# AdaLN-modulated linear attention block followed by top-2 mixture of experts

A Trainium2 kernel in raw Bass, and a series of changes to it. Each change is traced through the code, then its result is given.

The kernel runs eight batches through normalisation, linear attention with a short convolution, routing and a grouped expert MLP whose tokens are scattered to `x_sort` and gathered back from `o_sort`. Every engine walks the same tick order through `schedule`, so stages of different batches overlap, and counting semaphores order the queues. Attention products rotate through three PSUM banks; `bank_free` makes the Tensor queue wait until the use three places earlier in `ORDER` has been read. Each batch has 23 expert tiles, handled as 12 pairs and 6 groups, with weights in the `wbuf` ring and activations in the `xg`, `xs_t`, `hid` and `o_s` rings. The Vector queue's `comb` stages sum the gathered expert rows into `u`, and `fin` and `store` finish the batch.

## The inputs

The reference program's inputs, by name, type and shape:

~~~text
L0_attn_hidden_states: float32 [8, 1024, 128]
L0_attn_Wq: float32 [128, 128]
L0_attn_Wk: float32 [128, 128]
L0_attn_Wv: float32 [128, 128]
L0_attn_Wg: float32 [128, 128]
L0_attn_Wo: float32 [128, 128]
L0_attn_lepe_w: float32 [128, 1, 5]
L0_attn_lepe_b: float32 [128]
L0_ffn_Wg: float32 [128, 8]
L0_ffn_bg: float32 [8]
L0_ffn_W1: float32 [8, 128, 256]
L0_ffn_b1: float32 [8, 256]
L0_ffn_W2: float32 [8, 256, 128]
L0_ffn_b2: float32 [8, 128]
L0_c: float32 [8, 128]
L0_wmod: float32 [128, 768]
~~~

## The kernel

This version passes the check below. Parts that the changes do not touch are left out, as marked.

~~~python
from contextlib import ExitStack
import concourse.bass as bass
from concourse import mybir
F32 = mybir.dt.float32
F32R = mybir.dt.float32r
U32 = mybir.dt.uint32
I32 = mybir.dt.int32
ALU = mybir.AluOpType
ACT = mybir.ActivationFunctionType
AX_X = mybir.AxisListType.X
P = 128
B, S, D = 8, 1024, 128
HEADS, DK = 8, 16
TAPS = 5
PAD = TAPS // 2
E, HID = 8, 256
HH = HID // P
J = S // P
CH = 2
CT = S // CH
JC = CT // P
TOP = 2
TILES = (TOP * S + E * (P - 1)) // P
ROWS = TILES * P
GROUP = 4
GROUPS = -(-TILES // GROUP)
PAIRS = -(-TILES // 2)
WCOLS = 2 * HID + HH
TEMP = 5.0
EPS_GATE = 1e-9
EPS_LN = 1e-5
FAR = -3e38
BEGIN = [0, 164, 323, 482, 646, 807, 968, 1130]
BEGIN_EXPERTS = [0, 161, 323, 484, 646, 809, 991, 1151]
AT = {"load": -117, "zero": -35, "stat1_0": -84, "stat1_1": -76, "pow1": -55, "app1_0": -44, "app1_1": -37,
# ... lines 36 to 54 left out
EXPERTS = ("w", "xg", "xsT", "l1", "l2", "oev", "ost", "gat", "b2", "comb", "fin", "store")
BY_TICK = sorted((at + (BEGIN_EXPERTS if name.partition("_")[0] in EXPERTS else BEGIN)[b], b, k, name)
                 for k, (name, at) in enumerate(AT.items()) for b in range(B))
def schedule(stage):
    for _, b, _, name in BY_TICK:
        kind, _, n = name.partition("_")
        stage(b, kind, int(n) if n else 0)
USES = {"qkv": lambda n: [f"qkv_{2 * n}", f"qkv_{2 * n + 1}"], "vT": lambda n: ["vT_0", "vT_1"],
# ... lines 63 to 66 left out
BANKS = 3
ORDER = []
schedule(lambda b, kind, n: ORDER.extend((use, b) for use in USES[kind](n)) if kind in USES else None)
PLACE = {use: k for k, use in enumerate(ORDER)}
def owner_before(use, b):
    k = PLACE[use, b] - BANKS
    return ORDER[k] if k >= 0 else None
def adaln_moe_kernel(nc, x, wqkvg, wo, wmod, c_t, lepe, w_route, b_route, w_all, b2, rope, consts, out):
    with ExitStack() as ctx:
        def sb(name, shape, dt=F32):
            return ctx.enter_context(nc.sbuf_tensor(name, shape, dt))
        def ps(name, shape):
            return ctx.enter_context(nc.psum_tensor(name, shape, F32))
        def sem(name):
            return ctx.enter_context(nc.semaphore(name))
        def dram(name, shape):
            return nc.dram_tensor(name, shape, F32, kind="Internal").ap()
        LAG = 5
        SORTS = 4
        wmod_f = sb("wmod_f", [P, 6 * D])
        wqkvg_f = sb("wqkvg_f", [P, 4 * D])
        wo_f = sb("wo_f", [P, D])
        cond, silu = sb("cond", [P, B]), sb("silu", [P, B])
# ... lines 90 to 99 left out
        before, every = sb("before", [P, P], F32R), sb("every", [P, P], F32R)
        zero = sb("zero", [P, GROUP * D])
        minus_half = sb("minus_half", [P, J])
        var_eps = [sb(f"var_eps{i}", [P, J]) for i in range(2)]
# ... lines 104 to 113 left out
        xn = sb("xn", [P, J, D])
        h1 = [sb(f"h1_{i}", [P, S]) for i in range(2)]
        qk_cos = [sb(f"qk_cos{i}", [P, 2, 2 * D]) for i in range(2)]
        qk_sin = [sb(f"qk_sin{i}", [P, 2, 2 * D]) for i in range(2)]
# ... lines 118 to 131 left out
            "below", "th", "one_minus", "inv_minus", "root", "power"))
        top, key_top = sb("top", [P, J]), sb("key_top", [P, J])
        hot = sb("hot", [P, TOP, J * E])
        chosen = sb("chosen", [P, (J + 1) * E], F32R)
        z, total = sb("z", [P, J]), sb("total", [P, J])
        picked = sb("picked", [P, TOP, J * E])
        gates = sb("gates", [P, J, E])
        gates_t = [sb(f"gates_t{i}", [J * E, P]) for i in range(LAG)]
        gate2 = [sb(f"gate2_{i}", [P, TOP, J]) for i in range(LAG)]
        over = sb("over", [P, E, E])
        n_tiles, base, ends = sb("n_tiles", [P, E]), sb("base", [P, E]), sb("ends", [P, E])
        place = sb("place", [P, J * E])
        slots = [sb(f"slots{i}", [P, TOP * J], U32) for i in range(LAG)]
        past = sb("past", [1, TILES, E - 1])
        owner = [sb(f"owner{i}", [1, TILES], I32) for i in range(LAG)]
        x_sort = [dram(f"x_sort{i}", (ROWS, D)) for i in range(SORTS)]
        o_sort = [dram(f"o_sort{i}", (ROWS, D)) for i in range(2)]
        W_RING, XG_RING, XS_RING, HID_RING, O_RING = 8, 3, 2, 2, 2
        wbuf = [sb(f"wbuf{i}", [P, WCOLS]) for i in range(W_RING)]
        xg = [sb(f"xg{i}", [P, GROUP, D]) for i in range(XG_RING)]
        xs_t = [sb(f"xs_t{i}", [P, GROUP * P]) for i in range(XS_RING)]
        hid = [sb(f"hid{i}", [P, 2, HH, P]) for i in range(HID_RING)]
        o_s = [sb(f"o_s{i}", [P, GROUP, D]) for i in range(O_RING)]
        og = sb("og", [P, TOP, J, D])
        u = sb("u", [P, J, D])
        y = [sb(f"y{i}", [P, JC, D]) for i in range(CH)]
        bank = [ps(f"bank{i}", [P, 512]) for i in range(BANKS)]
        ps_x = ps("ps_x", [P, GROUP * P])
        ps_hid = [ps(f"ps_hid{i}", [P, 2, HH, P]) for i in range(2)]
        ps_o = ps("ps_o", [P, GROUP, D])
        ps_z = ps("ps_z", [P, 512])
        s_w = {k: sem(f"s_w_{k}") for k in ("mod", "attn", "ident", "small")}
        s_set, s_silu = sem("s_set"), sem("s_silu")
        s_mod_ps, s_mod, s_chain = sem("s_mod_ps"), sem("s_mod"), sem("s_chain")
        s_gab_dram, s_gab, s_wog = sem("s_gab_dram"), sem("s_gab"), sem("s_wog")
# ... lines 167 to 171 left out
        s_xn, s_xT, s_h1 = sem("s_xn"), sem("s_xT"), sem("s_h1")
        s_qkv, s_rot, s_v, s_qk = sem("s_qkv"), sem("s_rot"), sem("s_v"), sem("s_qk")
        s_vT, s_vt, s_kv, s_kvs = sem("s_vT"), sem("s_vt"), sem("s_kv"), sem("s_kvs")
        s_qT, s_qt, s_den, s_rden = sem("s_qT"), sem("s_qt"), sem("s_den"), sem("s_rden")
        s_dens, s_rx, s_rT, s_nm = sem("s_dens"), sem("s_rx"), sem("s_rT"), sem("s_nm")
        s_num, s_attn, s_tap, s_conv = sem("s_num"), sem("s_attn"), sem("s_tap"), sem("s_conv")
# ... lines 178 to 182 left out
        s_scat = [sem(f"s_scat{i}") for i in range(SORTS)]
        s_wb = [sem(f"s_wb{i}") for i in range(W_RING)]
        s_xg = [sem(f"s_xg{i}") for i in range(XG_RING)]
        s_xsT, s_xs, s_l1, s_gelu, s_l2, s_oe = (sem(n) for n in ("s_xsT", "s_xs", "s_l1", "s_gelu", "s_l2", "s_oe"))
        s_os = [sem(f"s_os{i}") for i in range(O_RING)]
        s_gat = [sem(f"s_gat{j}") for j in range(J)]
        s_b2, s_first, s_comb, s_fin = sem("s_b2"), sem("s_first"), sem("s_comb"), sem("s_fin")
        s_y = sem("s_y")
        s_store = [sem(f"s_store{c}") for c in range(CH)]
        ROUTE = 35
        SETS = 3
        READ = {"kv": [(s_kvs, 1, 1)], "den": [(s_dens, 1, 1)]}
# ... lines 195 to 203 left out
        for j in range(J):
            READ[f"qkv_{j}"] = [(s_v, J, j + 1)]
        READ["logit"], READ["prefix"], READ["gT"] = [(s_route, ROUTE, 1)], [(s_route, ROUTE, 29)], [(s_gt, 1, 1)]
        def of(use, b):
            return bank[PLACE[use, b] % BANKS]
        def nth(b, t):
            return b * TILES + t
        def group(b, g):
            return b * GROUPS + g
        def couple(b, h):
            return b * PAIRS + h
        def couple_tiles(n):
            return range(2 * n, min(2 * n + 2, TILES))
        def ring_count(k, ring):
            return 16 * (k // ring + 1)
# ... lines 219 to 221 left out
        def _(sp):
            def stage(b, kind, n):
                if kind == "load":
                    if b >= 2:
                        sp.wait_ge(s_x1, CH * (b - 1))
                    sp.dma_start(xs[b % 2][:, :, :], x[b].rearrange("(j p) d -> p j d", p=P)).then_inc(s_x[b % 2], 16)
                elif kind == "zero" and b < SORTS:
                    for g in range(GROUPS):
                        first, last = g * GROUP, min((g + 1) * GROUP, TILES)
                        sp.dma_start(x_sort[b][first * P:last * P, :].rearrange("(t p) d -> p t d", p=P),
                                     zero[:, 0:(last - first) * D].rearrange("p (t d) -> p t d", d=D)).then_inc(s_zero[b], 16)
                elif kind == "w":
                    k = nth(b, n)
                    if n == 0:
                        sp.wait_ge(s_owner, b + 1)
                    if k >= W_RING:
                        old_b, old_t = divmod(k - W_RING, TILES)
                        sp.wait_ge(s_l2, couple(old_b, old_t // 2) + 1)
                    e = sp.value_load(owner[b % LAG][0:1, n:n + 1], min_val=0, max_val=E - 1)
                    sp.dma_start(wbuf[k % W_RING][:, :], w_all[bass.ds(e, 1)].rearrange("a p f -> (a p) f"))\
                        .then_inc(s_wb[k % W_RING], 16)
                elif kind == "xg":
                    k, first = group(b, n), n * GROUP
                    many = min(GROUP, TILES - first)
                    if n == 0:
                        sp.wait_ge(s_scat[b % SORTS], 16 * TOP * J * (b // SORTS + 1))
                    if k >= XG_RING:
                        sp.wait_ge(s_xsT, k - XG_RING + 1)
                    sp.dma_start(xg[k % XG_RING][:, 0:many, :],
                                 x_sort[b % SORTS][first * P:(first + many) * P, :].rearrange("(t p) d -> p t d", p=P))\
                        .then_inc(s_xg[k % XG_RING], 16)
                elif kind == "store":
                    sp.wait_ge(s_y, CH * b + n + 1)
                    sp.dma_start(out[b][n * CT:(n + 1) * CT].rearrange("(j p) d -> p j d", p=P), y[n][:, :, :])\
                        .then_inc(s_store[n], 16)
            sp.dma_start(wmod_f[:, :], wmod).then_inc(s_w["mod"], 16)
            stage(0, "load", 0)
            sp.dma_start(rope_f[:, :, :, :], rope).then_inc(s_w["small"], 16)
            sp.dma_start(wo_f[:, :], wo).then_inc(s_w["small"], 16)
            sp.dma_start(lepe_f[:, :], lepe).then_inc(s_w["small"], 16)
            sp.dma_start(wr_f[:, :], w_route).then_inc(s_w["small"], 16)
            sp.dma_start(br_f[:, :], b_route.partition_broadcast(P)).then_inc(s_w["small"], 16)
            sp.dma_start(b2_f[:, :], b2).then_inc(s_w["small"], 16)
            sp.wait_ge(s_mod, 3)
            sp.dma_start(gab_dram, gab_row[:, :]).then_inc(s_gab_dram, 16)
            sp.wait_ge(s_gab_dram, 16)
            sp.dma_start(gab[:, :, :], gab_dram.partition_broadcast(P)).then_inc(s_gab, 16)
            sp.wait_ge(s_set, SETS)
            schedule(lambda b, kind, n: None if (b, kind) == (0, "load") else stage(b, kind, n))
            sp.wait_ge(s_store[0], 16 * B)
            sp.wait_ge(s_store[1], 16 * B)
        @block.tensor
        def _(pe):
            def bank_free(use, b):
                old = owner_before(use, b)
                if old is not None:
                    for s_read, per, n in READ[old[0]]:
                        pe.wait_ge(s_read, old[1] * per + n)
            def stage(b, kind, n):
                i = b % 2
                if kind == "xT":
                    pe.wait_ge(s_xn, CH * b + n + 1)
                    bank_free(f"xT_{n}", b)
                    for j in range(JC):
                        last = pe.transpose(of(f"xT_{n}", b)[:, j * P:(j + 1) * P], xn[:, n * JC + j, :], ident)
                    last.then_inc(s_xT, 1)
                elif kind == "qkv":
                    if b == 0 and n == 0:
                        pe.wait_ge(s_w["attn"], 16)
                    if n % 2 == 0:
                        pe.wait_ge(s_h1, CH * b + n // 2 + 1)
                    for j in (2 * n, 2 * n + 1):
                        t = slice(j * P, (j + 1) * P)
                        bank_free(f"qkv_{j}", b)
                        pe.matmul(of(f"qkv_{j}", b)[:, 0:3 * D], h1[i][:, t], wqkvg_f[:, 0:3 * D], start=True, stop=True)\
                            .then_inc(s_qkv, 1)
                elif kind == "vT":
                    pe.wait_ge(s_v, J * (b + 1))
                    for c in range(CH):
                        bank_free(f"vT_{c}", b)
                        for j in range(JC):
                            last = pe.transpose(of(f"vT_{c}", b)[:, j * P:(j + 1) * P], v[:, c * JC + j, 0:D], ident)
                        last.then_inc(s_vT, 1)
                elif kind == "kv":
                    pe.wait_ge(s_qk, J // 2 * (b + 1))
                    bank_free("kv", b)
                    for j in range(J):
                        last = pe.matmul(of("kv", b)[:, 0:D + 1], qk[:, j, D:2 * D], v[:, j, :], start=(j == 0),
                                         stop=(j == J - 1))
                    last.then_inc(s_kv, 1)
                elif kind == "qT":
                    pe.wait_ge(s_qk, J // 2 * (b + 1))
                    for c in range(CH):
                        bank_free(f"qT_{c}", b)
                        for j in range(JC):
                            last = pe.transpose(of(f"qT_{c}", b)[:, j * P:(j + 1) * P], qk[:, c * JC + j, 0:D], ident)
                        last.then_inc(s_qT, 1)
                elif kind == "den":
                    pe.wait_ge(s_kvs, b + 1)
                    pe.wait_ge(s_qt, CH * (b + 1))
                    bank_free("den", b)
                    for j in range(J):
                        last = pe.matmul(of("den", b)[:, j * HEADS:(j + 1) * HEADS], q_t[:, j * P:(j + 1) * P],
                                         ksum_s[:, :], start=True, stop=True)
                    last.then_inc(s_den, 1)
                elif kind == "dn":
                    t = slice(n * CT, (n + 1) * CT)
                    bank_free(f"num_{n}", b)
                    pe.matmul(of(f"num_{n}", b)[:, :], kv_s[:, :], q_t[:, t], start=True, stop=True).then_inc(s_nm, 1)
                    pe.wait_ge(s_rx, CH * b + n + 1)
                    bank_free(f"rden_{n}", b)
                    for j in range(JC):
                        k = (n * JC + j) * HEADS
                        last = pe.transpose(of(f"rden_{n}", b)[:, j * P:(j + 1) * P],
                                            rden_x[:, k:k + HEADS, :].rearrange("p h d -> p (h d)"), ident)
                    last.then_inc(s_rT, 1)
                elif kind == "gate":
                    bank_free(f"gate_{n}", b)
                    pe.matmul(of(f"gate_{n}", b)[:, :], wqkvg_f[:, 3 * D:], h1[i][:, n * CT:(n + 1) * CT], start=True,
                              stop=True).then_inc(s_gate, 1)
                elif kind == "out":
                    if b == 0 and n == 0:
# ... lines 344 to 346 left out
                    for j in range(JC):
                        t = n * JC + j
                        last = pe.matmul(of(f"out_{n}", b)[:, j * P:(j + 1) * P], heads[:, t * P:(t + 1) * P], wo_g[:, b, :],
                                         start=True, stop=True)
                    last.then_inc(s_out, 1)
                elif kind == "x1T":
# ... lines 353 to 357 left out
                elif kind == "logit":
# ... lines 359 to 362 left out
                    for j in range(J):
                        last = pe.matmul(of("logit", b)[:, j * E:(j + 1) * E], h2_t[:, j * P:(j + 1) * P], wr_f[:, :],
                                         start=True, stop=True)
                    last.then_inc(s_lg, 1)
                elif kind == "prefix":
# ... lines 368 to 371 left out
                    pos = of("prefix", b)[:, 0:(J + 1) * E]
                    pe.matmul(pos, before[:, :], chosen[:, :], start=True, stop=False)
                    for k in range(1, J + 1):
                        last = pe.matmul(pos[:, k * E:], every[:, :], chosen[:, 0:(J + 1 - k) * E], start=False,
# ... lines 376 to 381 left out
                elif kind == "xsT":
                    k = group(b, n)
                    pe.wait_ge(s_xg[k % XG_RING], ring_count(k, XG_RING))
                    if k >= 1:
                        pe.wait_ge(s_xs, k)
                    for t in range(min(GROUP, TILES - n * GROUP)):
                        last = pe.transpose(ps_x[:, t * P:(t + 1) * P], xg[k % XG_RING][:, t, :], ident)
                    last.then_inc(s_xsT, 1)
                elif kind == "l1":
                    k, g = couple(b, n), group(b, 2 * n // GROUP)
                    pe.wait_ge(s_xs, g + 1)
                    if k >= 2:
                        pe.wait_ge(s_gelu, k - 1)
                    for m in couple_tiles(n):
                        w = nth(b, m)
                        pe.wait_ge(s_wb[w % W_RING], ring_count(w, W_RING))
                        t = slice(m % GROUP * P, (m % GROUP + 1) * P)
                        for h in range(HH):
                            last = pe.matmul(ps_hid[k % 2][:, m % 2, h, :], wbuf[w % W_RING][:, h * P:(h + 1) * P],
                                             xs_t[g % XS_RING][:, t], start=True, stop=True)
                    last.then_inc(s_l1, 1)
                elif kind == "l2":
                    k, g = couple(b, n), group(b, 2 * n // GROUP)
                    pe.wait_ge(s_gelu, k + 1)
                    if g >= 1:
                        pe.wait_ge(s_oe, g)
                    for m in couple_tiles(n):
                        w = nth(b, m)
                        for h in range(HH):
                            last = pe.matmul(ps_o[:, m % GROUP, :], hid[k % HID_RING][:, m % 2, h, :],
                                             wbuf[w % W_RING][:, HID + h * D:HID + (h + 1) * D], start=(h == 0),
                                             stop=(h == HH - 1))
                    last.then_inc(s_l2, 1)
                elif kind == "b2":
                    pe.wait_ge(s_gt, b + 1)
                    if 2 * b + n >= 1:
                        pe.wait_ge(s_comb, J * b + n * JC)
                    pe.matmul(ps_z[:, :], gates_t[b % LAG][:, :], b2_f[:, n * CT:(n + 1) * CT], start=True, stop=True)\
                        .then_inc(s_b2, 1)
            pe.wait_ge(s_w["mod"], 32)
            pe.wait_ge(s_silu, 1)
            for m in range(6):
                pe.matmul(ps_z[:, m * B:(m + 1) * B], wmod_f[:, m * D:(m + 1) * D], silu[:, :], start=True, stop=True)
            for k, m in enumerate((2, 5)):
                last = pe.matmul(ps_hid[0][0:B, 0, k, :], silu[:, :], wmod_f[:, m * D:(m + 1) * D], start=True, stop=True)
            last.then_inc(s_mod_ps, 1)
            pe.wait_ge(s_w["ident"], 16)
            pe.wait_ge(s_mod, 3)
            schedule(stage)
        @block.scalar
        def _(act):
            def normalise(b, n, dst, src, c, done):
                act.wait_ge(s_rstd[n], b + 1)
                for j in range(c * JC, (c + 1) * JC):
                    last = act.activation(dst[:, j, :], src[:, j, :], ACT.Identity, bias=shift[n][:, j:j + 1],
                                          scale=rstd[n][:, j:j + 1])
                last.then_inc(done, 1)
            def stage(b, kind, n):
# ... lines 440 to 448 left out
                elif kind == "xT":
                    t = slice(n * CT, (n + 1) * CT)
                    act.wait_ge(s_xT, CH * b + n + 1)
                    if b >= 2 and n == 0:
                        act.wait_ge(s_gate, CH * (b - 1))
                    act.activation(h1[i][:, t], of(f"xT_{n}", b)[:, :], ACT.Identity, bias=mod[:, 0, b:b + 1],
                                   scale=mod[:, 1, b:b + 1]).then_inc(s_h1, 1)
                elif kind == "qkv":
                    for j in (2 * n, 2 * n + 1):
                        act.wait_ge(s_rot, J * b + j + 1)
                        act.activation(v[:, j, 0:D], of(f"qkv_{j}", b)[:, 2 * D:3 * D], ACT.Copy).then_inc(s_v, 1)
                elif kind == "vT":
                    if b == 0:
                        act.wait_ge(s_w["small"], 6 * 16)
                    else:
                        act.wait_ge(s_sum, CH * b)
                    for c in range(CH):
                        act.wait_ge(s_vT, CH * b + c + 1)
                        act.activation(v_t[:, PAD + c * CT:PAD + (c + 1) * CT], of(f"vT_{c}", b)[:, :], ACT.Identity,
                                       accum_out=v_sums[:, c:c + 1]).then_inc(s_vt, 1)
                    for c in range(CH):
                        act.activation(conv[:, c * CT:(c + 1) * CT], of(f"vT_{c}", b)[:, :], ACT.Identity,
                                       bias=lepe_f[:, TAPS:TAPS + 1], scale=lepe_f[:, PAD:PAD + 1]).then_inc(s_tap, 1)
                elif kind == "qT":
                    for c in range(CH):
                        act.wait_ge(s_qT, CH * b + c + 1)
                        act.activation(q_t[:, c * CT:(c + 1) * CT], of(f"qT_{c}", b)[:, :], ACT.Copy).then_inc(s_qt, 1)
                elif kind == "den":
                    act.wait_ge(s_rden, b + 1)
                    for c in range(CH):
                        h = slice(c * JC * HEADS, (c + 1) * JC * HEADS)
                        act.activation(rden_x[:, h, :], rden[:, h].unsqueeze(2).to_broadcast([P, JC * HEADS, DK]), ACT.Copy)\
                            .then_inc(s_rx, 1)
                elif kind == "dn":
                    act.wait_ge(s_nm, CH * b + n + 1)
                    if n == 0:
                        act.wait_ge(s_kvs, b + 1)
                        if b >= 1:
                            act.wait_ge(s_out, CH * b)
                    act.activation(heads[:, n * CT:(n + 1) * CT], of(f"num_{n}", b)[:, :], ACT.Identity, bias=v_sum[:, 0:1])\
                        .then_inc(s_num, 1)
                elif kind == "x1T":
                    act.wait_ge(s_x1T, CH * b + n + 1)
# ... lines 492 to 496 left out
                elif kind == "gT":
                    act.wait_ge(s_gT, b + 1)
                    if b >= LAG:
                        act.wait_ge(s_b2, CH * (b - LAG + 1))
                    act.activation(gates_t[b % LAG][:, :], of("gT", b)[0:J * E, 0:P], ACT.Copy).then_inc(s_gt, 1)
                elif kind == "xsT":
                    k, many = group(b, n), min(GROUP, TILES - n * GROUP)
                    act.wait_ge(s_xsT, k + 1)
                    if k >= XS_RING:
                        old_b, old_g = divmod(k - XS_RING, GROUPS)
                        act.wait_ge(s_l1, couple(old_b, min(PAIRS, (old_g + 1) * GROUP // 2)))
                    act.activation(xs_t[k % XS_RING][:, 0:many * P], ps_x[:, 0:many * P], ACT.Identity,
                                   bias=mod[:, 3, b:b + 1], scale=mod[:, 4, b:b + 1]).then_inc(s_xs, 1)
                elif kind == "l1":
                    k = couple(b, n)
                    act.wait_ge(s_l1, k + 1)
                    if k >= HID_RING:
                        act.wait_ge(s_l2, k - HID_RING + 1)
                    for m in couple_tiles(n):
                        w = wbuf[nth(b, m) % W_RING]
                        for h in range(HH):
                            last = act.activation(hid[k % HID_RING][:, m % 2, h, :], ps_hid[k % 2][:, m % 2, h, :],
                                                  ACT.Gelu, bias=w[:, 2 * HID + h:2 * HID + h + 1])
                    last.then_inc(s_gelu, 1)
                elif kind == "oev":
                    k, many = group(b, n), min(GROUP, TILES - n * GROUP)
                    act.wait_ge(s_l2, couple(b, min(PAIRS, (n + 1) * GROUP // 2)))
                    if k >= O_RING:
                        act.wait_ge(s_os[k % O_RING], ring_count(k - O_RING, O_RING))
                    act.activation(o_s[k % O_RING][:, 0:many, :], ps_o[:, 0:many, :], ACT.Copy).then_inc(s_oe, 1)
                elif kind == "ost":
                    k, first = group(b, n), n * GROUP
                    many = min(GROUP, TILES - first)
                    if b >= 2 and n == 0:
                        act.wait_ge(s_comb, J * (b - 1))
                    act.wait_ge(s_oe, k + 1)
                    act.dma_start(o_sort[b % 2][first * P:(first + many) * P, :].rearrange("(t p) d -> p t d", p=P),
                                 o_s[k % O_RING][:, 0:many, :]).then_inc(s_os[k % O_RING], 16)
            act.dma_start(cond[:, :], c_t).then_inc(s_w["mod"], 16)
            act.dma_start(consts_f[:, :], consts).then_inc(s_w["ident"], 16)
            act.dma_start(wqkvg_f[:, :], wqkvg).then_inc(s_w["attn"], 16)
            act.wait_ge(s_w["mod"], 32)
            act.activation(silu[:, :], cond[:, :], ACT.Silu).then_inc(s_silu, 1)
            act.wait_ge(s_w["ident"], 16)
# ... lines 541 to 546 left out
        def _(pool):
            def deviation(b, n):
                if b == 0 and n == 0:
                    pool.wait_ge(s_set, SETS)
                if b >= 1:
                    pool.wait_ge((s_xn, s_xn2)[n], CH * b)
                pool.wait_ge(s_veps[n], b + 1)
                pool.tensor_tensor(rstd[n][:, :], var_eps[n][:, :], minus_half[:, :], ALU.pow).then_inc(s_pw[n], 1)
                pool.wait_ge(s_pw[n], b + 1)
                pool.tensor_tensor(shift[n][:, :], minus_mean[n][:, :], rstd[n][:, :], ALU.mult).then_inc(s_rstd[n], 1)
            def stage(b, kind, n):
                i = b % 2
# ... lines 559 to 562 left out
                elif kind == "vT" and b == 0:
                    pool.wait_ge(s_w["small"], 6 * 16)
                    pool.wait_ge(s_gab, 16)
                    pool.tensor_tensor(wo_g[:, :, :], gab[:, :, 0:D], wo_f[:, :].unsqueeze(1).to_broadcast([P, B, D]),
                                       ALU.mult).then_inc(s_wog, 1)
                elif kind == "scat":
                    if n == 0:
                        pool.wait_ge(s_slot, b + 1)
                        if b < SORTS:
                            pool.wait_ge(s_zero[b], 16 * GROUPS)
                        else:
                            pool.wait_ge(s_xsT, group(b - SORTS + 1, 0))
                    for k in range(TOP):
                        at = slots[b % LAG][:, k * J + n:k * J + n + 1]
                        pool.indirect_dma_start(x_sort[b % SORTS], bass.IndirectOffsetOnAxis(ap=at, axis=0), xn2[i][:, n, :],
                                                None).then_inc(s_scat[b % SORTS], 16)
                elif kind == "gat":
                    if n == 0:
                        for r in range(O_RING):
                            pool.wait_ge(s_os[r], 16 * len(range(r, group(b + 1, 0), O_RING)))
                        if b >= 1:
                            pool.wait_ge(s_comb, J * b)
                    for k in range(TOP):
                        at = slots[b % LAG][:, k * J + n:k * J + n + 1]
                        pool.indirect_dma_start(og[:, k, n, :], None, o_sort[i],
                                                bass.IndirectOffsetOnAxis(ap=at, axis=0)).then_inc(s_gat[n], 16)
            schedule(stage)
        @block.vector
        def _(dve):
            def statistics(b, n, src, c):
                if b >= 1:
                    dve.wait_ge(s_rstd[n], b)
                for j in range(c * JC, (c + 1) * JC):
                    last = dve.bn_stats(stats[n][:, j, :], src[:, j, :])
                last.then_inc(s_stats[n], 1)
                dve.wait_ge(s_stats[n], CH * b + c + 1)
                dve.memset(scratch[:, :], 0.0)
                for j in range(c * JC, (c + 1) * JC):
                    last = dve.bn_aggr(mv[n][:, j, :], stats[n][:, j, :])
# ... lines 602 to 606 left out
            def by_expert(ap):
                return ap.unsqueeze(2).to_broadcast([P, J, E])
            def by_tile(ap):
                return ap.unsqueeze(1).to_broadcast([P, J, E])
            def step(b, n, ins):
                ins.then_inc(s_route, 1)
                if n not in (13, 24, ROUTE):
                    dve.wait_ge(s_route, ROUTE * b + n)
# ... lines 615 to 653 left out
            def put(b):
# ... lines 655 to 675 left out
                if b >= LAG:
                    k = nth(b - LAG + 1, 0) - 1
                    dve.wait_ge(s_wb[k % W_RING], ring_count(k, W_RING))
                step(b, 34, dve.tensor_reduce(owner[b % LAG][:, :], past[:, :, :], AX_X, ALU.add))
                dve.sem_inc(s_owner, 1)
                step(b, 35, dve.memset(scratch[:, :], 0.0))
            def sides(ap):
                return ap.rearrange("p (q h m) -> p q h m", q=2, h=2)
            def convolve(b, n):
                k = n + (n >= PAD)
                if n > 0:
                    dve.wait_ge(s_conv, (TAPS - 1) * b + n)
                dve.scalar_tensor_tensor(conv[:, :], v_t[:, k:k + S], lepe_f[:, k:k + 1], conv[:, :], ALU.mult, ALU.add)\
                    .then_inc(s_conv, 1)
            def stage(b, kind, n):
                i = b % 2
                half = slice(n * JC, (n + 1) * JC)
                if kind == "stat1":
                    if n == 0:
                        dve.wait_ge(s_x[i], 16 * (b // 2 + 1))
                    statistics(b, 0, xs[i], n)
                elif kind == "qkv":
                    if b == 0 and n == 0:
                        dve.wait_ge(s_w["small"], 6 * 16)
                    for j in (2 * n, 2 * n + 1):
                        dve.wait_ge(s_qkv, J * b + j + 1)
                        src = of(f"qkv_{j}", b)[:, 0:2 * D]
                        cos, sin = (rope_f[:, k, j, :].unsqueeze(1).to_broadcast([P, 2, D]) for k in range(2))
                        dve.tensor_tensor(qk_cos[n % 2][:, j % 2, :].rearrange("p (q d) -> p q d", q=2),
                                          src.rearrange("p (q d) -> p q d", q=2), cos, ALU.mult)
                        dve.tensor_tensor(sides(qk_sin[n % 2][:, j % 2, :]), sides(src)[:, :, ::-1, :],
                                          sin.rearrange("p q (h m) -> p q h m", h=2), ALU.mult).then_inc(s_rot, 1)
                    dve.wait_ge(s_rot, J * b + 2 * n + 2)
                    dve.tensor_tensor(qk[:, 2 * n:2 * n + 2, :], qk_cos[n % 2][:, :, :], qk_sin[n % 2][:, :, :], ALU.add)\
                        .then_inc(s_qk, 1)
                elif kind == "kv":
                    dve.wait_ge(s_vt, CH * (b + 1))
                    dve.tensor_tensor(v_sum[:, :], v_sums[:, 0:1], v_sums[:, 1:2], ALU.add)
                    dve.wait_ge(s_kv, b + 1)
                    src = of("kv", b)
                    dve.tensor_tensor(kv_s[:, :], src[:, 0:D], head_mask, ALU.mult)
                    dve.tensor_scalar(ksum_s[:, :], head_mask[:, ::DK], src[:, D:D + 1], None, ALU.mult).then_inc(s_kvs, 1)
                elif kind == "den":
# ... lines 719 to 753 left out
                elif kind == "comb":
# ... lines 755 to 762 left out
                    dve.scalar_tensor_tensor(u[:, n, :], og[:, 1, n, :], g[:, 1, n:n + 1], u[:, n, :], ALU.mult, ALU.add)\
                        .then_inc(s_comb, 1)
                elif kind == "fin":
                    dve.wait_ge(s_comb, J * b + (n + 1) * JC)
                    if b >= 1:
                        dve.wait_ge(s_store[n], 16 * b)
# ... lines 769 to 772 left out
            def at_least(g, up, size, start, done):
                dve.tensor_scalar(up, g, 0.0, 2.0, ALU.is_ge, ALU.mult)
                dve.scalar_tensor_tensor(size, g, -1.0, g, ALU.mult, ALU.max).then_inc(s_chain, 1)
                dve.wait_ge(s_chain, start + 1)
                dve.tensor_scalar(size, size, 0.25, None, ALU.max).then_inc(s_chain, 1)
                dve.wait_ge(s_chain, start + 2)
                dve.scalar_tensor_tensor(g, up, -1.0, size, ALU.add, ALU.mult).then_inc(done, 1)
# ... lines 780 to 794 left out
_OUT = (B, S, D)
def kernel(**inputs):
# ... lines 797 to 808 left out
    cos, sin = (np.tile(f(angle), (1, HEADS)) for f in (np.cos, np.sin))
# ... lines 810 to 812 left out
    of_row = np.tile(np.repeat(np.arange(HEADS), DK // 2), 2)
    of_col = np.arange(P) // DK
    rows = lambda v: np.tile(np.asarray(v, np.float32).reshape(1, -1), (P, 1))
# ... lines 816 to 839 left out
    aps = {k: nc.dram_tensor(f"in_{k}", v.shape, mybir.dt.from_np(v.dtype), kind="ExternalInput").ap()
           for k, v in arrays.items()}
    out = nc.dram_tensor("out", _OUT, F32, kind="ExternalOutput").ap()
# ... lines 843 to 846 left out
~~~

## The check

Each version is built for the chip and then run in the instruction-level simulator with its race detector on. The run must end, and the outputs must be finite and agree with the reference within bounds. A version can fail by a data race (a PSUM bank conflict among them), a semaphore race, a deadlock, NaN or inf, wrong values, a read of memory that it has not written, or a refusal by the build. The simulator fills memory that was never written with NaN and refuses most reads of bytes that still belong to an earlier tile.

## Change 1, to the kernel above

~~~diff
--- before.py
+++ after.py
@@ -580,8 +580,8 @@
                     if n == 0:
                         for r in range(O_RING):
                             pool.wait_ge(s_os[r], 16 * len(range(r, group(b + 1, 0), O_RING)))
-                        if b >= 1:
-                            pool.wait_ge(s_comb, J * b)
+                    if b >= 1:
+                        pool.wait_ge(s_comb, J * (b - 1) + n + 1)
                     for k in range(TOP):
                         at = slots[b % LAG][:, k * J + n:k * J + n + 1]
                         pool.indirect_dma_start(og[:, k, n, :], None, o_sort[i],
~~~

The `gat` stage on the Pool queue now waits before each gather `n` for `s_comb` to reach `J * (b - 1) + n + 1`, instead of once per batch for `J * b`. Two things are to be checked: whether that count proves every read of `og[:, :, n, :]` for the previous batch finished, and whether `o_sort`, `slots` and `s_gat[n]` are ordered by waits other than the one moved.

`gat` `n` overwrites `og[:, k, n, :]` for both `k`. The last instruction of `comb` `n` reads `og[:, 1, n, :]`, adds onto `u[:, n, :]` and increments `s_comb`: one per stage, J = 8 per batch, counted in order of `n` as `fin` does with `J * b + (n + 1) * JC`. Since it adds onto `u[:, n, :]`, the stage's earlier instructions on that in-order queue, and with them any read of `og[:, 0, n, :]`, come before it. So `J * (b - 1) + n + 1` is reached by `comb` `n` of batch `b - 1`: 1 for batch 1, n = 0, and 8 for n = 7. It never exceeds the former `J * b`, so no wait is harder to satisfy.

`o_sort[i]` is read after the `s_os[r]` waits, which stay under `n == 0` and count every store through batch `b`; `ost` overwrites it behind its own `act.wait_ge(s_comb, J * (b - 1))`. Those stores descend from `xg`, which waits for all 16 scatters of the batch, issued behind `s_slot`, so `slots` is written. The gathers that read `slots` can only start sooner than before, so whatever order holds back its rewriting is not weakened. `s_gat[n]` serves one column, and the `comb` now named reads what its two earlier gathers delivered.

Verdict: it passes the check.

Result: the version passed the check.

## Change 2, on top of change 1

~~~diff
--- before.py
+++ after.py
@@ -146,7 +146,7 @@
         owner = [sb(f"owner{i}", [1, TILES], I32) for i in range(LAG)]
         x_sort = [dram(f"x_sort{i}", (ROWS, D)) for i in range(SORTS)]
         o_sort = [dram(f"o_sort{i}", (ROWS, D)) for i in range(2)]
-        W_RING, XG_RING, XS_RING, HID_RING, O_RING = 8, 3, 2, 2, 2
+        W_RING, XG_RING, XS_RING, HID_RING, O_RING = 10, 3, 2, 4, 2
         wbuf = [sb(f"wbuf{i}", [P, WCOLS]) for i in range(W_RING)]
         xg = [sb(f"xg{i}", [P, GROUP, D]) for i in range(XG_RING)]
         xs_t = [sb(f"xs_t{i}", [P, GROUP * P]) for i in range(XS_RING)]
@@ -236,7 +236,7 @@
                         sp.wait_ge(s_owner, b + 1)
                     if k >= W_RING:
                         old_b, old_t = divmod(k - W_RING, TILES)
-                        sp.wait_ge(s_l2, couple(old_b, old_t // 2) + 1)
+                        sp.wait_ge(s_l2, group(old_b, old_t // GROUP) + 1)
                     e = sp.value_load(owner[b % LAG][0:1, n:n + 1], min_val=0, max_val=E - 1)
                     sp.dma_start(wbuf[k % W_RING][:, :], w_all[bass.ds(e, 1)].rearrange("a p f -> (a p) f"))\
                         .then_inc(s_wb[k % W_RING], 16)
@@ -293,15 +293,15 @@
                     for j in (2 * n, 2 * n + 1):
                         t = slice(j * P, (j + 1) * P)
                         bank_free(f"qkv_{j}", b)
-                        pe.matmul(of(f"qkv_{j}", b)[:, 0:3 * D], h1[i][:, t], wqkvg_f[:, 0:3 * D], start=True, stop=True)\
-                            .then_inc(s_qkv, 1)
+                        last = pe.matmul(of(f"qkv_{j}", b)[:, 0:3 * D], h1[i][:, t], wqkvg_f[:, 0:3 * D], start=True, stop=True)
+                    last.then_inc(s_qkv, 1)
                 elif kind == "vT":
                     pe.wait_ge(s_v, J * (b + 1))
                     for c in range(CH):
                         bank_free(f"vT_{c}", b)
                         for j in range(JC):
                             last = pe.transpose(of(f"vT_{c}", b)[:, j * P:(j + 1) * P], v[:, c * JC + j, 0:D], ident)
-                        last.then_inc(s_vT, 1)
+                    last.then_inc(s_vT, 1)
                 elif kind == "kv":
                     pe.wait_ge(s_qk, J // 2 * (b + 1))
                     bank_free("kv", b)
@@ -315,7 +315,7 @@
                         bank_free(f"qT_{c}", b)
                         for j in range(JC):
                             last = pe.transpose(of(f"qT_{c}", b)[:, j * P:(j + 1) * P], qk[:, c * JC + j, 0:D], ident)
-                        last.then_inc(s_qT, 1)
+                    last.then_inc(s_qT, 1)
                 elif kind == "den":
                     pe.wait_ge(s_kvs, b + 1)
                     pe.wait_ge(s_qt, CH * (b + 1))
@@ -411,7 +411,8 @@
                             last = pe.matmul(ps_o[:, m % GROUP, :], hid[k % HID_RING][:, m % 2, h, :],
                                              wbuf[w % W_RING][:, HID + h * D:HID + (h + 1) * D], start=(h == 0),
                                              stop=(h == HH - 1))
-                    last.then_inc(s_l2, 1)
+                    if n % 2 or n == PAIRS - 1:
+                        last.then_inc(s_l2, 1)
                 elif kind == "b2":
                     pe.wait_ge(s_gt, b + 1)
                     if 2 * b + n >= 1:
@@ -463,7 +464,7 @@
                     else:
                         act.wait_ge(s_sum, CH * b)
                     for c in range(CH):
-                        act.wait_ge(s_vT, CH * b + c + 1)
+                        act.wait_ge(s_vT, b + 1)
                         act.activation(v_t[:, PAD + c * CT:PAD + (c + 1) * CT], of(f"vT_{c}", b)[:, :], ACT.Identity,
                                        accum_out=v_sums[:, c:c + 1]).then_inc(s_vt, 1)
                     for c in range(CH):
@@ -471,7 +472,7 @@
                                        bias=lepe_f[:, TAPS:TAPS + 1], scale=lepe_f[:, PAD:PAD + 1]).then_inc(s_tap, 1)
                 elif kind == "qT":
                     for c in range(CH):
-                        act.wait_ge(s_qT, CH * b + c + 1)
+                        act.wait_ge(s_qT, b + 1)
                         act.activation(q_t[:, c * CT:(c + 1) * CT], of(f"qT_{c}", b)[:, :], ACT.Copy).then_inc(s_qt, 1)
                 elif kind == "den":
                     act.wait_ge(s_rden, b + 1)
@@ -511,7 +512,7 @@
                     k = couple(b, n)
                     act.wait_ge(s_l1, k + 1)
                     if k >= HID_RING:
-                        act.wait_ge(s_l2, k - HID_RING + 1)
+                        act.wait_ge(s_l2, (k - HID_RING) // 2 + 1)
                     for m in couple_tiles(n):
                         w = wbuf[nth(b, m) % W_RING]
                         for h in range(HH):
@@ -520,7 +521,7 @@
                     last.then_inc(s_gelu, 1)
                 elif kind == "oev":
                     k, many = group(b, n), min(GROUP, TILES - n * GROUP)
-                    act.wait_ge(s_l2, couple(b, min(PAIRS, (n + 1) * GROUP // 2)))
+                    act.wait_ge(s_l2, group(b, n) + 1)
                     if k >= O_RING:
                         act.wait_ge(s_os[k % O_RING], ring_count(k - O_RING, O_RING))
                     act.activation(o_s[k % O_RING][:, 0:many, :], ps_o[:, 0:many, :], ACT.Copy).then_inc(s_oe, 1)
@@ -698,7 +699,7 @@
                     if b == 0 and n == 0:
                         dve.wait_ge(s_w["small"], 6 * 16)
                     for j in (2 * n, 2 * n + 1):
-                        dve.wait_ge(s_qkv, J * b + j + 1)
+                        dve.wait_ge(s_qkv, J // 2 * b + j // 2 + 1)
                         src = of(f"qkv_{j}", b)[:, 0:2 * D]
                         cos, sin = (rope_f[:, k, j, :].unsqueeze(1).to_broadcast([P, 2, D]) for k in range(2))
                         dve.tensor_tensor(qk_cos[n % 2][:, j % 2, :].rearrange("p (q d) -> p q d", q=2),
~~~

The change enlarges the `wbuf` and `hid` rings, signals `s_qkv`, `s_vT`, `s_qT` and `s_l2` once per pair or group, and rewrites their waits. Two things are to be checked: whether each `s_l2` target covers the last read of the `wbuf` or `hid` data, or the last write of the `ps_o` data, that it guards, and whether no `bank_free` wait ahead of a deferred increment depends on that increment.

`l2` increments `s_l2` at n = 1, 3, ..., 11: six per batch, one per group. Matmuls complete in program order (the Trainium skill, "TensorE: Matmul & The Clock Gate"), so each count covers both pairs. Load `k` reuses tile `k - 10`'s `wbuf` and waits for that tile's group; `l2` itself waited for `s_gelu`, so the bias reads are over. Gelu `k` overwrites pair `k - 4`, which lies in group `(k - 4) // 2`; `oev` waits for its own group. No target names a later `l2` than in the version it starts from: tile T's group ends at pair 2(T//4)+1, within the pair of T + 2, and Gelu's ends by `k - 3`, formerly `k - 2`.

`s_qkv` rises 4 per batch against `J // 2 * b + j // 2 + 1`; `s_vT` and `s_qT` rise once against `b + 1`. A stage's two uses enter `ORDER` together, so with `BANKS = 3` the second's `bank_free` names a use from before the stage. The consumer stages always needed both members, and the printed `s_vt` and `s_qt` waits ask for `CH * (b + 1)`, so nothing ahead of the increment needs it.

Verdict: it passes the check.

Result: the version passed the check.

## Change 3, on top of change 1

~~~diff
--- before.py
+++ after.py
@@ -698,7 +698,7 @@
                     if b == 0 and n == 0:
                         dve.wait_ge(s_w["small"], 6 * 16)
                     for j in (2 * n, 2 * n + 1):
-                        dve.wait_ge(s_qkv, J * b + j + 1)
+                        dve.wait_ge(s_qkv, J // 2 * b + j // 2 + 1)
                         src = of(f"qkv_{j}", b)[:, 0:2 * D]
                         cos, sin = (rope_f[:, k, j, :].unsqueeze(1).to_broadcast([P, 2, D]) for k in range(2))
                         dve.tensor_tensor(qk_cos[n % 2][:, j % 2, :].rearrange("p (q d) -> p q d", q=2),
~~~

The Vector queue's wait on `s_qkv` before each rotation now uses the target `J // 2 * b + j // 2 + 1` in place of `J * b + j + 1`. Two things are to be checked: whether `s_qkv` at that target proves the matmul into `of(f"qkv_{j}", b)` finished, and whether the Scalar copy into `v`, which waits only for `s_rot`, still follows that matmul.

On the Tensor queue every matmul into `of(f"qkv_{j}", b)` carries its own `.then_inc(s_qkv, 1)`, so `s_qkv` rises by 8 per batch and matmul `j` is proved only by `J * b + j + 1`. The new target for batch 0 is 1 for j = 0, which is that count, and again 1 for j = 1, where 2 is needed. Matmul 0 alone releases both rotations. The second `dve.tensor_tensor` into `qk_cos[0]` may therefore read the bank of `qkv_1` while matmul 1 writes it. The gap widens: j = 7 waits for 4, and batch 1 waits for 5 to 8, all reached by batch 0's eight increments.

The Scalar copy into `v` waits for `s_rot`, which the Vector queue raises after reading the same bank, so it too can precede the matmul. That is a second fault, met later because it needs the rotation's own increment first. In the first fault the Tensor and Vector engines touch one bank on all partitions unordered; on the chip an overlap is a `PSUM_COLLISION`, whose reads are mostly wrong (the Trainium skill, "PSUM — Partial Sum Buffer").

Verdict: it fails with a data race.

Result: the version failed with a data race.

~~~text
PsumBankConflict: PSUM bank conflict (core 0): DVE READ(bank0) and the earlier PE WRITE(bank0) both use PSUM bank 0, partitions 0-31, and nothing orders them: the earlier instruction is PE instruction #18 and engine DVE is only synchronized with PE instructions through #17. Two engines may not access one 2048-byte PSUM bank within the same 32-partition quadrant at the same time, reads included and whether or not their bytes overlap (here partitions 0-127 on PE and 0-127 on DVE): the bank is one single-ported RAM per partition and the hardware does not arbitrate. On trn2 the NEFF runs to completion and NRT reports TRAINIUM_NC_ERROR_TYPE_PSUM_COLLISION (NRT_EXEC_COMPLETED_WITH_ERR, code 1004), a colliding read can return corrupted data and a colliding Activation or DVE write is mostly dropped; measured for every pairing of a PE write, an Activation read or write and a DVE read or write in one block, clean across quadrants and across banks. Order the two with a semaphore wait, or put them on different banks. (neuron-cc's scheduler fences such pairs, in a pass concourse does not run; Tile serializes the accesses to each PSUM bank.)
[cut]
~~~
